# A change to a kernel

A Trainium2 kernel in raw Bass. Each change is traced through the code before it is run; then its result is given, and at the end why.

## The inputs

From the reference program:

~~~python
kernel_name = 'mk_adj_ffn_d1_adj_r2_4bbfc5'
~~~

The reference program's inputs, by name, type and shape:

~~~text
x: float32 [10000, 128]
adj: float32 [10000, 10000]
L0_gnn_item_feat: float32 [10000, 128]
L0_gnn_W_item: float32 [128, 128]
L0_gnn_b_item: float32 [128]
L0_gnn_W_user: float32 [128, 128]
L0_gnn_b_user: float32 [128]
L0_ffn_gate_w: float32 [128, 8]
L0_ffn_gate_b: float32 [8]
L0_ffn_w1: float32 [8, 128, 512]
L0_ffn_b1: float32 [8, 512]
L0_ffn_w2: float32 [8, 512, 128]
L0_ffn_b2: float32 [8, 128]
~~~

## The kernel

This version passes the check below. Parts that the changes do not touch are left out, as marked.

~~~python
from contextlib import ExitStack
import concourse.bass as bass
from concourse import mybir
ALU = mybir.AluOpType
ACT = mybir.ActivationFunctionType
AX = mybir.AxisListType
F32 = mybir.dt.float32
F32R = mybir.dt.float32r
U32 = mybir.dt.uint32
HID = 128
USERS = 10000
ITEMS = 10000
TILES = 4
TP = 125
BLOCK = TILES * TP
BLOCKS = USERS // BLOCK
FULL = ITEMS // 128
REM = ITEMS - FULL * 128
PACK = 3 * REM
CHUNKS = FULL + 1
SIZES = [4] * 19 + [3]
GROUPS = len(SIZES)
FIRST = [sum(SIZES[:g]) for g in range(GROUPS)]
# ... lines 24 to 26 left out
PER_RAW = GROUPS // RAW
PEEL = 4
COUNTED = BLOCKS - 3
EARLY = 2
assert sum(SIZES) == CHUNKS and GMAX <= 4 and BLOCKS * BLOCK == USERS
EXPERTS = 8
FF = 512
FC = FF // 128
CAP = -(-5 * USERS // (4 * EXPERTS))
WHOLE = ((4, 124), (3, 124), (3, 124), (3, 114))
RANK_UNITS = (WHOLE,) * 6 + (((4, 124), (3, 124), (3, 124), (2, 125)), ((4, 122), (4, 122), (3, 102)))
UNIT_SHAPE = [shape for units in RANK_UNITS for shape in units]
UNITS = len(UNIT_SHAPE)
RANK_AT = [sum(len(units) for units in RANK_UNITS[:r]) for r in range(EXPERTS + 1)]
RANK = [r for r, units in enumerate(RANK_UNITS) for _ in units]
UNIT_AT = [sum(t * p for t, p in units[:k]) for units in RANK_UNITS for k in range(len(units))]
UNIT_END = [at + t * p for at, (t, p) in zip(UNIT_AT, UNIT_SHAPE)]
UNIT = max(t * p for t, p in UNIT_SHAPE)
UNITS_E = len(WHOLE)
# ... lines 46 to 58 stand in the diff
HM_RING = 2
REC = 132
C_GATE, C_RSTD, C_NB, C_TOK = 128, 129, 130, 131
NO_TOKEN = 16384
assert COUNTED * BLOCK > EXPERTS * UNIT_END[EARLY - 1]
BEYOND = 1.0e6
ALL_OF_17 = (BLOCKS // 2 - 1) * TILES * 16
ALL_LANDED = BLOCKS // 2 * TILES * 16
EPS = 1e-5
CLIP = 1.0e4
W2 = FC * HID + FC + 1
COLS = {}
# ... lines 71 to 83 stand in the diff
            return ctx.enter_context(nc.sbuf_tensor(name, shape, dt))
        def sem(name):
            return ctx.enter_context(nc.semaphore(name))
        cst_at = -(-nc.sbuf_base // 32) * 32
        cst = sb("cst", [128, NCONST])
        w_user_lo = nc.alloc_sbuf_tensor_at("w_user_lo", [128, HID], F32R, offset=cst_at + 4 * COLS["w_user"][0])
        tri = nc.alloc_sbuf_tensor_at("tri", [TP, TP], F32R, offset=cst_at + 4 * COLS["tri"][0])
        w_user_hi = sb("w_user_hi", [128, HID], F32R)
        def const(name, rows=128):
            a, b = COLS[name]
            return cst[0:rows, a:b]
        ident = const("ident")
        turn_w = cst[:, COLS["ident"][0]:COLS["gate_w"][1]]
        h_hi = sb("h_hi", [128, CHUNKS * HID], F32R)
        h_at = nc.sbuf_base
        h_lo = sb("h_lo", [128, CHUNKS * HID], F32R)
        h_raw = nc.alloc_sbuf_tensor_at("h_raw", [128, CHUNKS * HID], F32, offset=h_at)
        raw_at = nc.sbuf_base
# ... lines 102 to 108 stand in the diff
        rows = sb("rows", [TP, TILES, HID])
        xlT_lo = nc.alloc_sbuf_tensor_at("xlT_lo", [128, BLOCK], F32R, offset=rows_at)
        cols_at = -(-nc.sbuf_base // 32) * 32
        colsT = sb("colsT", [128, BLOCK])
        xlT_hi = nc.alloc_sbuf_tensor_at("xlT_hi", [128, BLOCK], F32R, offset=cols_at)
        gnn = sb("gnn", [128, BLOCK])
        w_item, b_item = gnn[:, 0:HID], gnn[:, HID:2 * HID]
        late = sb("late", [128, 2 * TILES * REC])
# ... lines 117 to 142 left out
        place = sb("place", [TP, TILES, EXPERTS])
        placed = sb("placed", [TP, TILES, EXPERTS])
        pos1 = sb("pos1", [TP, TILES])
        drop = sb("drop", [TP, TILES])
        slotf = sb("slotf", [TP, TILES])
        slot = sb("slot", [TP, 2, TILES], U32)
        tok = sb("tok", [TP, 2, TILES])
# ... lines 150 to 162 stand in the diff
        def tail(rows, ring, *shape):
            n = 1
            for s in shape:
                n *= s
            a = tail_at[0]
            tail_at[0] += ring * n
            assert tail_at[0] <= RAW * GMAX * BLOCK
# ... lines 170 to 175 left out
        weight_slots = -(-tail_at[0] // (GMAX * BLOCK))
        recq = tail(TP, BODY, 4, REC)
        x2q = tail(TP, 2, 4, HID)
        early_slots = -(-tail_at[0] // (GMAX * BLOCK))
# ... lines 180 to 182 left out
        SORT_AT = 16 * HID
        w1_hi, w1_lo = in_h_lo(SORT_AT, FF), in_h_lo(SORT_AT + 2 * FF, FF)
        x2q_hi, x2q_lo = in_h_lo(SORT_AT + 4 * FF, UNIT), in_h_lo(SORT_AT + 4 * FF + 2 * UNIT, UNIT)
        FFN_HIGH = (SORT_AT + 4 * FF + 4 * UNIT - 1) // (GMAX * HID) + 1
        assert FFN_HIGH <= GROUPS - HI_RING
        yT = tail(128, YT_RING, UNIT)
        y, ypos, yneg, ymask = (tail(TP, 1, 4 * HID) for _ in range(4))
# ... lines 190 to 197 stand in the diff
        _, ps_x, _, ps_h0, ps_h1 = bank[2:7]
        TURN = HID + EXPERTS
        ps_turn, ps_turn_last = ([t[0:TP, a:a + 2 * TURN].rearrange("p (j c) -> p j c", j=2) for t, a in pair]
                                 for pair in (((bank[2], 0), (bank[4], 0)),
                                              ((bank[6], 0), (bank[7], 2 * EXPERTS))))
        ps_count = bank[7][0:TP, 0:EXPERTS]
        ps_total = bank[7][0:TP, EXPERTS:2 * EXPERTS]
        ps_h = [ps_h0, ps_h1]
# ... lines 206 to 217 stand in the diff
        items_loaded = [sem(f"items_loaded{i}") for i in range(2)]
        h_product = sem("h_product")
        h_biased = sem("h_biased")
        h_hi_ready = sem("h_hi_ready")
        h_lo_ready = sem("h_lo_ready")
        h_packed = sem("h_packed")
        raw_loaded = [sem(f"raw_loaded{i}") for i in range(RAW)]
        hi_ready = sem("hi_ready")
        lo_ready = sem("lo_ready")
        hi_used = sem("hi_used")
# ... lines 228 to 246 left out
        x1_ready = sem("x1_ready")
        var_ready = sem("var_ready")
        rstd_ready = sem("rstd_ready")
        norm_ready = sem("norm_ready")
        shifted = sem("shifted")
        exp_done = sem("exp_done")
        run_ready = sem("run_ready")
# ... lines 254 to 260 stand in the diff
        w2_loaded = [sem(f"w2_loaded{i}") for i in range(2)]
        recq_loaded = [sem(f"recq_loaded{i}") for i in range(BODY)]
        x2q_ready = sem("x2q_ready")
        x2q_turned = sem("x2q_turned")
        x2q_hi_ready = sem("x2q_hi_ready")
        x2q_lo_ready = sem("x2q_lo_ready")
        w1_hi_ready = sem("w1_hi_ready")
# ... lines 268 to 281 left out
        class Chain:
            def __init__(self, eng, s, per):
                self.eng, self.s, self.per, self.n, self.base = eng, s, per, 0, 0
            def round(self, r):
                assert self.n in (0, self.per), (self.n, self.per)
                self.n, self.base = 0, r * self.per
            def did(self, ins):
                ins.then_inc(self.s, 1)
                self.n += 1
            def link(self, ins):
                self.did(ins)
                self.eng.wait_ge(self.s, self.base + self.n)
        def blocks(eng, body):
            for i in range(PEEL // 2):
                for q in range(2):
                    body(i, q)
            with eng.Fori(PEEL // 2, BLOCKS // 2 - 1) as i:
# ... lines 299 to 307 left out
        def is_last(b, of=1):
            return isinstance(b, int) and b >= BLOCKS - of
# ... lines 310 to 317 left out
        def group_cols(g):
            return SIZES[g] * BLOCK
        def full_cols(g):
            return (SIZES[g] - (g == GROUPS - 1)) * BLOCK
        def loads(b, g):
            extra = 1 if g % RAW == (GROUPS - 1) % RAW else 0
            return (b * (PER_RAW + extra) + g // RAW + 1 + (1 if g == GROUPS - 1 else 0)) * 16
# ... lines 325 to 327 left out
        def wait_on_pool(pool, s, n, cell=0):
            pool.wait_ge(s, n)
            return nc.gpsimd.tensor_tensor(carrier_pool[:, cell:cell + 1], one[:, 0:1], one[:, 0:1], ALU.add)
        block = ctx.enter_context(nc.Block())
        @block.sync
        def _(sp):
            def load_items(g):
# ... lines 335 to 338 left out
                sp.dma_start(items[:, g % 2, 0:b - a], items_t[:, a:b]).then_inc(items_loaded[g % 2], 16)
            def body(i, q):
                b = i * 2 + q
                fixed = isinstance(b, int)
                for g in range(GROUPS):
                    if not fixed or b > 0 or g >= RAW:
                        sp.wait_ge(lo_used, b * GROUPS + g - RAW + 1)
                    last = g == GROUPS - 1
                    n = (SIZES[g] - last) * BLOCK
                    a = FIRST[g] * BLOCK
                    adj_b = adj_m[b] if fixed else adj_m[bass.ds(b, 1), :, :].rearrange("o p n -> (o p) n")
                    sp.dma_start(raw[:, g % RAW, 0:n], adj_b[:, a:a + n],
                                 max_dma_last_dim=16384).then_inc(raw_loaded[g % RAW], 16)
                    if fixed and b == 1 and g == 2:
                        pack_h()
                    if last:
                        rem_b = adj_r[b] if fixed else adj_r[bass.ds(b, 1), :, :].rearrange("o p n -> (o p) n")
                        sp.dma_start(raw[0:PACK, g % RAW, n:n + BLOCK], rem_b).then_inc(raw_loaded[g % RAW], 16)
                    if fixed and b == 0 and g + 2 < GROUPS:
                        load_items(g + 2)
            def pack_h():
                sp.wait_ge(set_up, 8)
                sp.wait_ge(h_lo_ready, GROUPS)
# ... lines 362 to 364 left out
            sp.dma_start(cst[:, :], consts).then_inc(consts_loaded, 16)
            sp.dma_start(gnn[:, 0:2 * HID], item_consts).then_inc(consts_loaded, 16)
# ... lines 367 to 374 left out
            def load_w1(r):
                w1_e = w1[bass.ds(expert[r], 1), :, :].rearrange("o p n -> (o p) n")
# ... lines 377 to 379 left out
            def load_w2(r):
                w2_e = w2[bass.ds(expert[r], 1), :, :].rearrange("o p n -> (o p) n")
# ... lines 382 to 384 left out
            def load_rec(n):
                at, t = expert[RANK[n]] * SLOTS_E + UNIT_AT[n], tiles(n)
# ... lines 387 to 397 left out
                sp.dma_start(recq[0:slot_rows(n), n % BODY, 0:t, :].rearrange("p j c -> p (j c)"),
                             rec_d[bass.ds(at, unit_cols(n)), :].rearrange("(p j) c -> p (j c)", j=t)
                             ).then_inc(recq_loaded[n % BODY], 16)
            def store_last_x1():
                sp.wait_ge(x1_ready, BLOCKS)
                sp.dma_start(out[(BLOCKS - 1) * BLOCK:USERS, :].rearrange("(p j) d -> p j d", j=TILES),
                             rec[:, 1, :, 0:HID]).then_inc(stored, 16)
            sp.wait_ge(lo_used, (BLOCKS - 1) * GROUPS + RAW + weight_slots)
            load_w1(0)
            load_w2(0)
            sp.wait_ge(lo_used, (BLOCKS - 1) * GROUPS + RAW + early_slots)
            for n in range(UNITS):
                r, k = RANK[n], n - RANK_AT[RANK[n]]
                if n == UNITS_E:
                    store_last_x1()
                    sp.wait_ge(order_ready, 2)
                    expert.append(sp.value_load(order_rest[0:1, 1:2], min_val=0, max_val=EXPERTS - 1))
# ... lines 415 to 419 left out
                if n == UNITS_E:
                    load_w2(1)
                    expert.extend(sp.value_load(order_rest[0:1, m:m + 1], min_val=0, max_val=EXPERTS - 1)
# ... lines 423 to 434 left out
        def _(act):
            x_rows = x.rearrange("(r j) d -> r (j d)", j=TILES)
            parts = ((0, 112), (112, TP))
            def load_x(i, q):
                b = i * 2 + q
                for lo, hi in parts:
                    act.dma_start(xb[lo:hi, :, :].rearrange("p j d -> p (j d)"),
# ... lines 442 to 447 stand in the diff
                m = n - HID if g == GROUPS - 1 else n
                last = nc.scalar.copy(h_hi[:, a:a + m], h_raw[:, a:a + m])
                if m < n:
                    last = nc.scalar.copy(h_hi[0:REM, a + m:a + n], h_raw[0:REM, a + m:a + n])
                last.then_inc(h_hi_ready, 1)
            def high(b, g):
                act.wait_ge(raw_loaded[g % RAW], loads(b, g))
                if not isinstance(b, int) or b > 0 or g >= HI_RING:
                    act.wait_ge(hi_used, b * GROUPS + g - HI_RING + 1)
                    act.wait_ge(lo_ready, b * GROUPS + g - HI_RING + 1)
                if g == HI_RING - 1 and (not isinstance(b, int) or b > 0):
                    act.wait_ge(lo_used, b * GROUPS)
# ... lines 460 to 464 left out
            def take_gnn(n, q):
                act.wait_ge(lo_used, (n + 1) * GROUPS)
                if not isinstance(n, int) or n > 0:
                    act.wait_ge(x1_turned, n)
                nc.scalar.activation(gnn[:, 0:BLOCK], acc[q][:, 0:BLOCK], ACT.Relu,
                                     bias=const("b_user")).then_inc(gnn_ready, 1)
            def take_x1(n, q, pairs):
# ... lines 472 to 475 left out
                for half, turned in enumerate(ps_turn_last if is_last(n) else ps_turn):
# ... lines 477 to 486 left out
            def take_xl(b):
# ... lines 488 to 490 left out
                nc.scalar.copy(xlT_hi[:, :], ps_x[:, 0:BLOCK]).then_inc(xlT_ready, 1)
            def exps(m):
                act.wait_ge(shifted, m + 1)
                nc.scalar.activation(ex[:, :, :], lgm[:, :, :], ACT.Exp).then_inc(exp_done, 1)
            def body(i, q):
                b = i * 2 + q
# ... lines 497 to 502 stand in the diff
                        take_gnn(b - 1, 1 - q)
                    if g == 6:
                        normalize_x(b)
                    if g == 7 and (not fixed or b > 1):
                        exps(b - 2)
                    if g == 8 and not is_last(b):
                        act.wait_ge(xl_ready, b + 1)
                        load_x(i + q, 1 - q)
                    if g == 6 and is_last(b):
                        take_x1(b - 1, 0, i + q - 1)
                    if g == 10 and (not fixed or 0 < b < BLOCKS - 1):
                        take_x1(b - 1, 1 - q, i + q - 1)
                    if g == 11 and is_last(b):
# ... lines 516 to 518 left out
                    if g == 13:
                        if not fixed or b > 0:
# ... lines 521 to 524 left out
            nc.scalar.copy(w_user_hi[:, :], const("w_user")).then_inc(w_user_hi_ready, 1)
# ... lines 526 to 597 left out
                    take_mid(at - LAG_MID)
                if has(at, LAG_Y, 3):
                    take_y(at - LAG_Y)
            steps(act, step)
        @block.vector
        def _(dve):
            v = nc.vector
# ... lines 605 to 611 stand in the diff
            gate_b = const("gate_b", TP).rearrange("p (j e) -> p j e", j=TILES)
            def each(t):
                return t[:, :].unsqueeze(2).broadcast_to([TP, TILES, EXPERTS])
            def h_bias(g):
                dve.wait_ge(h_product, g + 1)
                n, a = SIZES[g], FIRST[g] * HID
                m = n - 1 if g == GROUPS - 1 else n
                last = v.tensor_tensor(h_raw[:, a:a + m * HID].rearrange("p (c d) -> p c d", d=HID),
                                       ps_h[g % 2][:, 0:m * HID].rearrange("p (c d) -> p c d", d=HID),
                                       b_item.unsqueeze(1).broadcast_to([128, m, HID]), ALU.add)
                if m < n:
                    last = v.tensor_tensor(h_raw[0:REM, a + m * HID:a + n * HID], ps_h[g % 2][0:REM, m * HID:n * HID],
                                           b_item[0:REM, :], ALU.add)
                last.then_inc(h_biased, 1)
            def h_low(g):
                dve.wait_ge(h_hi_ready, g + 1)
                a, n = FIRST[g] * HID, SIZES[g] * HID
                m = n - HID if g == GROUPS - 1 else n
                last = v.tensor_tensor(h_lo[:, a:a + m], h_raw[:, a:a + m], h_hi[:, a:a + m].bitcast(F32), ALU.subtract)
                if m < n:
                    last = v.tensor_tensor(h_lo[0:REM, a + m:a + n], h_raw[0:REM, a + m:a + n],
                                           h_hi[0:REM, a + m:a + n].bitcast(F32), ALU.subtract)
                last.then_inc(h_lo_ready, 1)
            def low(b, g):
                dve.wait_ge(hi_ready, b * GROUPS + g + 1)
# ... lines 637 to 643 left out
            def variance(rows_of, stats, means, out_var, own_chain, done):
                for j in range(TILES):
                    last = v.bn_stats(stats[:, j, :], rows_of[:, j, 0:HID])
                own_chain.did(last)
# ... lines 648 to 650 left out
                own_chain.link(last)
                v.tensor_scalar(out_var[:, :].unsqueeze(2), means[:, :, 1:2], EPS, None,
                                ALU.add).then_inc(done, 1)
            def x_variance(i, q):
                b = i * 2 + q
                x_chain.round(b)
                dve.wait_ge(x_loaded[q], (i + 1) * 32)
                variance(xb[:, :, :], xst, xmv, xve, x_chain, x_var)
            def x_offset(b):
# ... lines 660 to 662 left out
                v.scalar_tensor_tensor(out=xnb[:, :].unsqueeze(2), in0=xmv[:, :, 0:1], scalar=-1.0,
                                       in1=xrs[:, :].unsqueeze(2), op0=ALU.mult,
                                       op1=ALU.mult).then_inc(x_norm, 1)
            def xl_low(b):
                dve.wait_ge(xlT_ready, b + 1)
                v.tensor_tensor(xlT_lo[:, :], ps_x[:, 0:BLOCK], xlT_hi[:, :].bitcast(F32),
                                ALU.subtract).then_inc(xlT_lo_ready, 1)
            def add_x(n):
                dve.wait_ge(gnn_ready, n + 1)
                dve.wait_ge(xT_loaded, (n + 1) * 16)
                v.tensor_tensor(gnn[:, :], gnn[:, :], xT[:, :], ALU.add).then_inc(x1T_ready, 1)
            def x1_variance(n, q):
                x1_chain.round(n)
                dve.wait_ge(x1_ready, n + 1)
                variance(rec[:, q, :, :], st, mv, ve, x1_chain, var_ready)
            def x1_offset(n, q):
                dve.wait_ge(rstd_ready, n + 1)
                v.scalar_tensor_tensor(out=rec[:, q, :, C_NB:C_NB + 1], in0=mv[:, :, 0:1], scalar=-1.0,
                                       in1=rec[:, q, :, C_RSTD:C_RSTD + 1], op0=ALU.mult,
                                       op1=ALU.mult).then_inc(norm_ready, 1)
            def choose(n, q):
                chain.round(n)
                dve.wait_ge(x1_ready, n + 1)
                dve.wait_ge(rstd_ready, n + 1)
                for half, turned in enumerate(ps_turn_last if is_last(n) else ps_turn):
                    pair = slice(2 * half, 2 * half + 2)
                    chain.link(v.tensor_tensor(lg[:, pair, :], turned[:, :, HID:TURN],
                                               rec[:, q, pair, C_RSTD:C_RSTD + 1].broadcast_to([TP, 2, EXPERTS]),
                                               ALU.mult))
                chain.link(v.tensor_tensor(lg[:, :, :], lg[:, :, :], gate_b, ALU.add))
                chain.did(v.tensor_scalar(tok[:, :, :], tok[:, :, :], float(BLOCK), None, ALU.add))
                chain.link(v.tensor_reduce(mx[:, :], lg[:, :, :], AX.X, ALU.max))
                v.tensor_tensor(lgm[:, :, :], lg[:, :, :], each(mx), ALU.subtract).then_inc(shifted, 1)
            def pick(n):
                dve.wait_ge(shifted, n + 1)
                chain.link(v.scalar_tensor_tensor(out=wmask[:, :, :], in0=lgm[:, :, :], scalar=0.0, in1=rev,
                                                  op0=ALU.is_ge, op1=ALU.mult))
                chain.link(v.tensor_reduce(best[:, :], wmask[:, :, :], AX.X, ALU.max))
                chain.link(v.tensor_tensor(oh[:, :, :], rev, each(best), ALU.is_equal))
                chain.did(v.tensor_copy(run[:, 0, :], oh[:, 0, :]))
# ... lines 703 to 729 stand in the diff
            def by_place(t):
                return t.unsqueeze(2).broadcast_to([1, EXPERTS, EXPERTS])
            def scratch_at(at):
                def scratch(n):
                    at[0] += n
                    return h_raw[0:1, at[0] - n:at[0]]
                return scratch
            def note_landed(link, kept, late_unit, n):
                link(v.tensor_scalar(late_unit, const("unit_end", 1), kept, None, ALU.is_gt))
                v.tensor_scalar(landed_at[:, n:n + UNITS_E], late_unit, float(TILES * 16),
                                float(ALL_OF_17), ALU.mult, ALU.add).then_inc(order_ready, 1)
            def find_first():
                first_chain.round(0)
# ... lines 743 to 746 left out
                dve.wait_ge(hi_used, (BLOCKS - 1) * GROUPS + 5)
                first_chain.link(v.scalar_tensor_tensor(out=key, in0=cut[0:1, :], scalar=float(2 * EXPERTS),
                                                        in1=number, op0=ALU.mult, op1=ALU.add))
                first_chain.link(v.tensor_tensor(more, by_place(key), by_expert(key), ALU.is_ge))
                first_chain.link(v.tensor_reduce(rank, more, AX.X, ALU.add))
                first_chain.link(v.tensor_scalar(leads, rank, float(EXPERTS), None, ALU.is_equal))
                first_chain.did(v.tensor_scalar(lead[:, :], leads, BEYOND, None, ALU.mult))
                first_chain.did(v.tensor_tensor(of_e, leads, number, ALU.mult))
                first_chain.link(v.tensor_tensor(of_n, leads, cut[0:1, :], ALU.mult))
                first_chain.did(v.tensor_reduce(placed_e, of_e, AX.X, ALU.add))
                first_chain.link(v.tensor_reduce(kept, of_n, AX.X, ALU.add))
                first_chain.did(v.tensor_scalar(order[:, 0:1], placed_e, -1.0, float(EXPERTS), ALU.mult, ALU.add))
                note_landed(first_chain.link, kept, scratch(UNITS_E), 0)
            def find_rest():
                rest_chain.round(0)
                scratch = scratch_at([0])
                kept_e, key, rank, placed_e, of_n = (scratch(EXPERTS) for _ in range(5))
                kept = scratch(1)
# ... lines 765 to 772 stand in the diff
                rest_chain.link(v.tensor_tensor(key, key, lead[:, :], ALU.add))
                rest_chain.link(v.tensor_tensor(more, by_place(key), by_expert(key), ALU.is_ge))
                rest_chain.link(v.tensor_reduce(rank, more, AX.X, ALU.add))
                rest_chain.link(v.tensor_tensor(here, by_expert(rank), by_place(number), ALU.is_equal))
                rest_chain.did(v.tensor_tensor(of_e, here, by_expert(number), ALU.mult))
                rest_chain.link(v.tensor_tensor(of_n, here[:, 1, :], cut[0:1, :], ALU.mult))
                rest_chain.did(v.tensor_reduce(placed_e, of_e, AX.X, ALU.add))
                rest_chain.link(v.tensor_reduce(kept, of_n, AX.X, ALU.add))
                rest_chain.did(v.tensor_scalar(order_rest, placed_e, -1.0, float(EXPERTS), ALU.mult, ALU.add))
                note_landed(rest_chain.link, kept, scratch(UNITS_E), UNITS_E)
            def assign(n, q):
                dve.wait_ge(count_done, n + 1)
                dve.wait_ge(run_ready, n + 1)
                chain.link(v.tensor_tensor(place[:, :, :], run[:, :, :].bitcast(F32),
                                           ps_count.unsqueeze(1).broadcast_to([TP, TILES, EXPERTS]), ALU.add))
                chain.link(v.tensor_tensor(placed[:, :, :], place[:, :, :], oh[:, :, :], ALU.mult))
                chain.link(v.tensor_reduce(pos1[:, :], placed[:, :, :], AX.X, ALU.add))
            def settle(n, q):
                chain.did(v.tensor_scalar(over[:, :], pos1[:, :], float(CAP), None, ALU.is_gt))
                chain.did(v.tensor_scalar(base[:, :], best[:, :], -float(SLOTS_E), float(SLOTS - 1),
                                          ALU.mult, ALU.add))
                chain.did(v.tensor_tensor(counts[:, :], counts[:, :].bitcast(F32), run[:, 3, :].bitcast(F32), ALU.add))
                dve.wait_ge(exp_done, n + 1)
                chain.did(v.tensor_reduce(exs[:, :], ex[:, :, :], AX.X, ALU.add))
                chain.link(v.tensor_scalar(rec[:, q, :, C_TOK:C_TOK + 1].bitcast(U32), tok[:, 0, :].unsqueeze(2),
                                           0.0, None, ALU.add))
                chain.did(v.scalar_tensor_tensor(out=drop[:, :], in0=pos1[:, :], scalar=0.5, in1=over[:, :],
                                                 op0=ALU.is_lt, op1=ALU.max))
                chain.did(v.tensor_tensor(slotf[:, :], base[:, :], pos1[:, :], ALU.add))
                chain.link(v.reciprocal(rec[:, q, :, C_GATE:C_GATE + 1], exs[:, :].unsqueeze(2)))
                chain.did(v.scalar_tensor_tensor(out=kept_out[:, q, :], in0=drop[:, :], scalar=-BEYOND,
                                                 in1=tok[:, 1, :], op0=ALU.mult, op1=ALU.add))
                v.scalar_tensor_tensor(out=slot[:, q, :], in0=drop[:, :], scalar=BEYOND,
                                       in1=slotf[:, :], op0=ALU.mult, op1=ALU.add).then_inc(slots_ready, 1)
            def body(i, q):
                b = i * 2 + q
                fixed = isinstance(b, int)
                for g in range(GROUPS):
                    low(b, g)
                    if fixed and b == 0 and g + 1 < GROUPS:
                        h_low(g + 1)
                    if fixed and b == 0 and g + 2 < GROUPS:
                        h_bias(g + 2)
                    if g == 1:
                        x_offset(b)
                    if g == 2 and (not fixed or b > 1):
                        choose(b - 2, q)
                    if g == 3 and (not fixed or b > 1):
                        pick(b - 2)
                    if is_last(b):
                        if g == 4:
# ... lines 824 to 830 stand in the diff
                        if g == 10:
                            pick(b - 1)
                        if g == 11:
                            find_first()
                        if g == 12:
                            assign(b - 1, 0)
                            settle(b - 1, 0)
                    if g == 7 and (not fixed or b > 1):
                        assign(b - 2, q)
                    if g == 8 and (not fixed or b > 1):
                        settle(b - 2, q)
                    if g == 5 and (not fixed or 0 < b < BLOCKS - 1):
                        add_x(b - 1)
# ... lines 844 to 850 stand in the diff
                        xl_low(b)
                    if g == 17 and (not fixed or b < BLOCKS - 1):
                        x_variance(i + q, 1 - q)
                    if g == 19 and fixed and b == 0:
                        dve.wait_ge(h_product, GROUPS)
                        v.memset(rec[:, :, :, :], 0.0)
            v.memset(one[:, :], 1.0).then_inc(set_up, 1)
            v.memset(neghalf[:, :], -0.5).then_inc(set_up, 1)
            dve.wait_ge(consts_loaded, 32)
            v.tensor_copy(tok[:, :, :].rearrange("p a j -> p (a j)"), const("tok", TP)).then_inc(set_up, 1)
            v.tensor_scalar(counts[:, :], const("gate_b", TP)[:, 0:EXPERTS], 0.0, None, ALU.mult).then_inc(set_up, 1)
            v.tensor_copy(tri[:, :], const("tri", TP)).then_inc(set_up, 1)
# ... lines 863 to 865 left out
            v.tensor_tensor(w_user_lo[:, :], const("w_user"), w_user_hi[:, :].bitcast(F32),
                            ALU.subtract).then_inc(w_user_lo_ready, 1)
            for lo, hi in ((32, 64), (64, 128)):
                v.tensor_scalar(h_hi[lo:hi, FULL * HID:CHUNKS * HID], ident[lo:hi, :], 0.0, None,
                                ALU.mult).then_inc(set_up, 1)
            v.memset(colsT[:, 0:HID], 1.0 / HID).then_inc(gate_mean_set, 1)
            dve.wait_ge(gate_mean_done, 1)
            v.tensor_tensor(const("gate_w"), const("gate_w"), ps_x[:, 0:EXPERTS], ALU.subtract).then_inc(gate_centred, 1)
# ... lines 874 to 888 left out
            def gate_and_add(n):
# ... lines 890 to 894 left out
                mask = mask.bitcast(U32)
                if n > 0:
                    dve.wait_ge(yout_ready, n)
                v.tensor_tensor(yf.rearrange("p (j d) -> p j d", j=t),
                                ps_out[0:p, 0:d].rearrange("p (j d) -> p j d", j=t),
                                recq[0:p, r, 0:t, C_GATE:C_GATE + 1].broadcast_to([p, t, HID]),
                                ALU.mult).then_inc(y_gated, 1)
# ... lines 902 to 904 left out
                v.tensor_scalar(mask, yf, 0.0, 0.0, ALU.mult, ALU.not_equal).then_inc(y_parts, 1)
                dve.wait_ge(y_parts, n * 3 + 1)
                v.tensor_tensor(pos, pos, neg, ALU.add).then_inc(y_parts, 1)
# ... lines 908 to 912 left out
                v.tensor_scalar(tokq[0:p, u, 0:t].unsqueeze(2).bitcast(U32), recq[0:p, r, 0:t, C_TOK:C_TOK + 1].bitcast(U32),
                                0, None, ALU.add)
                v.tensor_tensor(yout[0:p, u, 0:t, :], yf.rearrange("p (j d) -> p j d", j=t), recq[0:p, r, 0:t, 0:HID],
                                ALU.add).then_inc(yout_ready, 1)
# ... lines 917 to 942 left out
        def _(pool):
# ... lines 944 to 953 left out
            def scatter(m, q):
                wait_on_pool(pool, slots_ready, m + 1, q)
                for j in range(TILES):
                    p.indirect_dma_start(rec_d, bass.IndirectOffsetOnAxis(ap=slot[:, q, j:j + 1], axis=0),
                                         rec[:, q, j, :], None, bounds_check=SLOTS - 1,
                                         oob_is_err=False).then_inc(scattered[q], 16)
            def pass_on(q):
                for j in range(TILES):
# ... lines 962 to 1011 stand in the diff
                pool.wait_ge(yout_ready, n + 1)
                for j in range(tiles(n)):
                    p.indirect_dma_start(out, bass.IndirectOffsetOnAxis(
                        ap=tokq[0:slot_rows(n), n % YRING, j:j + 1].bitcast(U32), axis=0),
                        yout[0:slot_rows(n), n % YRING, j, :], None, bounds_check=USERS - 1,
                        oob_is_err=False).then_inc(sent[n % YRING], 16)
        @block.tensor
        def _(pe):
# ... lines 1020 to 1029 left out
            def high_part(b, q, g):
                fixed = isinstance(b, int)
                if fixed and b == 0:
                    pe.wait_ge(h_hi_ready, g + 1)
                    pe.wait_ge(h_lo_ready, g + 1)
                elif g == 0 and (not fixed or b > 1):
                    pe.wait_ge(gnn_ready, b - 1)
                pe.wait_ge(hi_ready, b * GROUPS + g + 1)
                for c in range(min(SIZES[g], FULL - FIRST[g])):
                    k = FIRST[g] + c
                    a = a_hi[:, g % HI_RING, c * BLOCK:(c + 1) * BLOCK]
                    nc.tensor.matmul(acc[q][:, 0:BLOCK], h_hi[:, k * HID:(k + 1) * HID], a,
                                     start=(k == 0), stop=False)
                    last = nc.tensor.matmul(acc[q][:, 0:BLOCK], h_lo[:, k * HID:(k + 1) * HID], a,
                                            start=False, stop=False)
                last.then_inc(hi_used, 1)
            def low_part(b, q, g):
                pe.wait_ge(lo_ready, b * GROUPS + g + 1)
                for c in range(min(SIZES[g], FULL - FIRST[g])):
                    k = FIRST[g] + c
                    last = nc.tensor.matmul(acc[q][:, 0:BLOCK], h_hi[:, k * HID:(k + 1) * HID],
                                            a_lo[:, g % RAW, c * BLOCK:(c + 1) * BLOCK],
                                            start=False, stop=False)
                if g == GROUPS - 1:
# ... lines 1054 to 1056 left out
                    last = nc.tensor.matmul(acc[q][:, 0:BLOCK], h_hi[:, FULL * HID:CHUNKS * HID],
                                            a_hi[:, g % HI_RING, c * BLOCK:(c + 1) * BLOCK],
# ... lines 1059 to 1067 left out
            def users(b, q):
                pe.wait_ge(xlT_lo_ready, b + 1)
                nc.tensor.matmul(acc[q][:, 0:BLOCK], w_user_hi[:, :], xlT_hi[:, :], start=False, stop=False)
                nc.tensor.matmul(acc[q][:, 0:BLOCK], w_user_lo[:, :], xlT_hi[:, :], start=False, stop=False)
                nc.tensor.matmul(acc[q][:, 0:BLOCK], w_user_hi[:, :], xlT_lo[:, :], start=False,
                                 stop=False).then_inc(users_done, 1)
            def turn_x1(n):
# ... lines 1075 to 1078 left out
                turned = ps_turn_last if is_last(n) else ps_turn
# ... lines 1080 to 1087 left out
            def total(m):
                pe.wait_ge(run_ready, m + 1)
                nc.tensor.matmul(ps_total, ones, run[:, 3, :], start=True, stop=False)
                nc.tensor.matmul(ps_total, ones, counts[:, :], start=False, stop=True).then_inc(total_done, 1)
            def body(i, q):
                b = i * 2 + q
                fixed = isinstance(b, int)
                for g in range(GROUPS):
                    if fixed and b == 0 and g + 2 < GROUPS:
# ... lines 1097 to 1100 left out
                    elif not fixed or b > 0:
                        low_part(b - 1, 1 - q, GROUPS - 1)
                    if g == 4 and (not fixed or b > 1):
                        if fixed and b == BLOCKS - 2:
                            total(b - 2)
                        count(b - 2)
                    if g == (3 if is_last(b) else 5) and (not fixed or b > 0):
# ... lines 1108 to 1112 left out
                    if is_last(b):
                        if g == 10:
                            count(b - 1)
                        if g >= GROUPS - EARLY:
                            turn_slots(g - GROUPS + EARLY)
# ... lines 1118 to 1161 left out
            nc.tensor.matmul(ps_x[:, 0:EXPERTS], colsT[:, 0:HID], const("gate_w"), start=True,
# ... lines 1163 to 1167 left out
            low_part(BLOCKS - 1, 1, GROUPS - 1)
# ... lines 1169 to 1198 left out
def kernel(x, adj, L0_gnn_item_feat, L0_gnn_W_item, L0_gnn_b_item, L0_gnn_W_user, L0_gnn_b_user,
           L0_ffn_gate_w, L0_ffn_gate_b, L0_ffn_w1, L0_ffn_b1, L0_ffn_w2, L0_ffn_b2):
    import numpy as np
    import concourse.bacc as bacc
    from concourse.bass_utils import run_bass_kernel_spmd
    adj_t = np.asarray(adj).reshape(BLOCKS, TP, TILES, ITEMS).transpose(0, 3, 2, 1)
    adj_m = np.ascontiguousarray(
        adj_t[:, :FULL * 128].reshape(BLOCKS, FULL, 128, TILES, TP).transpose(0, 2, 1, 3, 4)
    ).reshape(BLOCKS, 128, FULL * BLOCK)
    adj_r = np.tile(adj_t[:, FULL * 128:].reshape(BLOCKS, REM, BLOCK), (1, 3, 1))
    consts = np.zeros((128, NCONST), np.float32)
    def put(name, a):
        lo, hi = COLS[name]
        consts[:a.shape[0], lo:hi] = a
    q = np.arange(TP)
    put("ident", np.eye(128, dtype=np.float32))
    put("tri", (q[:, None] < q[None, :]).astype(np.float32))
    put("rev", np.tile((EXPERTS - np.arange(EXPERTS)).astype(np.float32), (TP, TILES)))
    tok = q[:, None] * TILES + np.arange(TILES)[None, :] - BLOCK
    put("tok", np.concatenate([tok, tok + BEYOND], axis=1).astype(np.float32))
    put("w_user", np.asarray(L0_gnn_W_user).T)
# ... lines 1220 to 1234 stand in the diff
        "items_t": np.ascontiguousarray(np.asarray(L0_gnn_item_feat).T),
        "x": np.ascontiguousarray(np.asarray(x)),
        "x_t": np.ascontiguousarray(np.asarray(x).reshape(BLOCKS, TP, TILES, HID).transpose(0, 3, 2, 1)
                                    ).reshape(BLOCKS, HID, BLOCK),
        "consts": consts,
        "item_consts": np.concatenate([np.asarray(L0_gnn_W_item).T, np.tile(np.asarray(L0_gnn_b_item), (128, 1))],
                                      axis=1),
        "w1": np.ascontiguousarray(np.asarray(L0_ffn_w1)),
        "w2": np.concatenate([
# ... lines 1244 to 1249 stand in the diff
           for name, a in arrays.items()]
    rec_d = nc.dram_tensor("records", (SLOTS, REC), F32, kind="Internal").ap()
    out = nc.dram_tensor("out", (USERS, HID), F32, kind="ExternalOutput").ap()
    build(nc, *aps, rec_d, out)
    r = run_bass_kernel_spmd(nc, [arrays], core_ids=[0])
    return r.results[0]["out"]
~~~

## The check

Each version is built for the chip and then run in the instruction-level simulator with its race detector on. The run must end, and the outputs must be finite and agree with the reference within bounds. A version can fail by a data race, a semaphore race, a deadlock, NaN or inf, wrong values, a read of memory that it has not written, or a refusal by the build. The simulator fills memory that was never written with NaN and refuses most reads of bytes that still belong to an earlier tile.

## Change 1, to the kernel above

~~~diff
--- before.py
+++ after.py
@@ -46,13 +46,12 @@
 LEAST_FIRST = -(-COUNTED * BLOCK // EXPERTS)
 MOST = [CAP] + [min(CAP, (USERS - LEAST_FIRST) // r) for r in range(1, EXPERTS)]
 assert all(UNIT_END[RANK_AT[r + 1] - 1] >= MOST[r] for r in range(EXPERTS)) and UNIT <= 512
-RUN = 14
-RUNS = 120
-SLOTS_E = RUNS * RUN
-assert SLOTS_E >= max(UNIT_END)
+BLANKS = 8
+BLANK = -(-max(UNIT_END) // (2 * BLANKS)) * 2
+SLOTS_E = BLANKS * BLANK
 SLOTS = EXPERTS * SLOTS_E
-EDGE = EXPERTS * RUN
-assert max(RUNS, EDGE) <= TP
+BLANK_AT = {(1, 1): 0, (1, 7): 1, (1, 13): 2, (2, 2): 3, (2, 9): 4, (2, 16): 5, (3, 2): 6, (3, 9): 7}
+assert 3 * BLANK >= BLOCK and 6 * BLANK >= 2 * BLOCK and BLANKS * BLANK >= 3 * BLOCK
 BODY = 8
 LAG_IN, LAG_MID, LAG_Y, LAG_OUT = 1, 2, 3, 4
 YRING = YT_RING = 4
@@ -71,13 +70,12 @@
 _at = 0
 for _name, _n in (("ident", HID), ("gate_w", EXPERTS), ("w_user", HID), ("tri", TP), ("rev", TILES * EXPERTS), ("tok", 2 * TILES),
                   ("gate_b", TILES * EXPERTS),
-                  ("run_at", 1), ("run_no", EXPERTS), ("edge_of", EXPERTS),
-                  ("starts", RUNS), ("edge_no", 1), ("edge_at", 1), ("b_user", 1),
+                  ("b_user", 1),
                   ("unit_end", UNITS_E)):
     COLS[_name] = (_at, _at + _n)
     _at += _n
 NCONST = _at
-def build(nc, adj_m, adj_r, items_t, x, x_t, consts, item_consts, w1, w2, rec_d, out):
+def build(nc, adj_m, adj_r, items_t, x, x_t, consts, item_consts, w1, w2, blank, rec_d, out):
     ctx = ExitStack()
     with ctx:
         def sb(name, shape, dt=F32):
@@ -102,7 +100,6 @@
         raw = sb("raw", [128, RAW, GMAX * BLOCK])
         a_lo = nc.alloc_sbuf_tensor_at("a_lo", [128, RAW, GMAX * BLOCK], F32R, offset=raw_at)
         a_hi = sb("a_hi", [128, HI_RING, GMAX * BLOCK], F32R)
-        zeros = h_raw[:, 0:RUN * REC]
         xb = sb("xb", [TP, TILES, HID])
         xT = sb("xT", [128, BLOCK])
         rows_at = -(-nc.sbuf_base // 32) * 32
@@ -150,13 +147,6 @@
         kept_out = sb("kept_out", [TP, 2, TILES], U32)
         over = sb("over", [TP, TILES])
         cut = sb("cut", [TP, EXPERTS])
-        used = sb("used", [RUNS, EXPERTS])
-        clear_runs = sb("clear_runs", [RUNS, EXPERTS], U32)
-        cut_of = sb("cut_of", [EDGE, EXPERTS])
-        begun = h_raw[0:EDGE, RUN * REC:RUN * REC + RUNS]
-        edge, runs_begun, edge_no, edge_slot, taken = (sb(name, [EDGE, 1]) for name in
-                                                       ("edge", "runs_begun", "edge_no", "edge_slot", "taken"))
-        clear_edge = sb("clear_edge", [EDGE, 1], U32)
         base = sb("base", [TP, TILES])
         tail_at = [0]
         rawf = raw[:, :, :].rearrange("p r n -> p (r n)")
@@ -190,8 +180,8 @@
         yout = tail(TP, YRING, 4, HID)
         tokq = tail(TP, YRING, 4)
         order = sb("order", [1, 1], U32)
-        order_rest = clear_runs[0:1, :]
-        lead = used[0:1, :]
+        order_rest = sb("order_rest", [1, EXPERTS], U32)[:, :]
+        lead = sb("lead", [1, EXPERTS])
         landed_at = sb("landed_at", [1, BODY], U32)
         bank = [ctx.enter_context(nc.psum_tensor(f"bank{i}", [128, 512], F32)) for i in range(8)]
         acc = bank[0:2]
@@ -206,12 +196,8 @@
         ps_mid = [bank[0], bank[2], bank[3], bank[1]]
         ps_in, ps_y, ps_out = bank[4], bank[5], bank[6]
         consts_loaded = sem("consts_loaded")
-        zeros_set = sem("zeros_set")
         total_done = sem("total_done")
-        clear_runs_ready = sem("clear_runs_ready")
-        clear_edge_ready = sem("clear_edge_ready")
-        runs_cleared = sem("runs_cleared")
-        edges_cleared = sem("edges_cleared")
+        blanked = sem("blanked")
         scattered = [sem(f"scattered{i}") for i in range(2)]
         passed_on = [sem(f"passed_on{i}") for i in range(2)]
         set_up = sem("set_up")
@@ -254,7 +240,7 @@
         count_done = sem("count_done")
         slots_ready = sem("slots_ready")
         dve_chain = sem("dve_chain")
-        dve_unused_chain = sem("dve_unused_chain")
+        dve_kept_chain = sem("dve_kept_chain")
         x_chain_done = sem("x_chain_done")
         x1_chain_done = sem("x1_chain_done")
         w1_loaded = [sem(f"w1_loaded{i}") for i in range(2)]
@@ -442,6 +428,10 @@
                                   x_rows[bass.ds(b * TP + lo, hi - lo), :]).then_inc(x_loaded[q], 16)
             def load_xT(b):
                 act.dma_start(xT[:, :], x_t[bass.ds(b, 1), :, :].rearrange("o p n -> (o p) n")).then_inc(xT_loaded, 16)
+            def lay_blank(k):
+                slots = rec_d.rearrange("(e r) c -> e r c", e=EXPERTS)[:, k * BLANK:(k + 1) * BLANK, :]
+                act.dma_start(slots.rearrange("e (h r) c -> e h (r c)", h=2),
+                              blank.rearrange("e (h r) c -> e h (r c)", h=2)).then_inc(blanked, 16)
             def h_high(g):
                 act.wait_ge(h_biased, g + 1)
                 a, n = FIRST[g] * HID, SIZES[g] * HID
@@ -497,6 +487,8 @@
                 fixed = isinstance(b, int)
                 for g in range(GROUPS):
                     high(b, g)
+                    if fixed and (b, g) in BLANK_AT:
+                        lay_blank(BLANK_AT[b, g])
                     if fixed and b == 0 and g + 1 < GROUPS:
                         h_high(g + 1)
                     if g == 4 and (not fixed or b > 0):
@@ -605,7 +597,7 @@
             chain = Chain(dve, dve_chain, 23)
             x_chain = Chain(dve, x_chain_done, 2)
             x1_chain = Chain(dve, x1_chain_done, 2)
-            unused_chain = Chain(dve, dve_unused_chain, 9)
+            kept_chain = Chain(dve, dve_kept_chain, 1)
             first_chain = Chain(dve, dve_first_chain, 11)
             rest_chain = Chain(dve, dve_rest_chain, 12)
             rev = const("rev", TP).rearrange("p (j e) -> p j e", j=TILES)
@@ -703,27 +695,10 @@
                 chain.link(v.tensor_tensor(run[:, 1, :], oh[:, 0, :], oh[:, 1, :], ALU.add))
                 chain.link(v.tensor_tensor(run[:, 2, :], run[:, 1, :].bitcast(F32), oh[:, 2, :], ALU.add))
                 v.tensor_tensor(run[:, 3, :], run[:, 2, :].bitcast(F32), oh[:, 3, :], ALU.add).then_inc(run_ready, 1)
-            def find_unused():
+            def find_kept():
                 dve.wait_ge(total_done, 1)
-                unused_chain.round(0)
-                unused_chain.link(v.tensor_scalar(cut[:, :], ps_total, float(CAP), None, ALU.min))
-                unused_chain.did(v.tensor_scalar(used[:, :], cut[0:RUNS, :], const("run_at", RUNS), BEYOND,
-                                                 ALU.is_gt, ALU.mult))
-                unused_chain.link(v.tensor_tensor(cut_of[:, :], cut[0:EDGE, :], const("edge_of", EDGE), ALU.mult))
-                unused_chain.link(v.tensor_reduce(edge[:, :], cut_of[:, :], AX.X, ALU.add))
-                v.tensor_tensor(clear_runs[:, :], used[:, :], const("run_no", RUNS),
-                                ALU.add).then_inc(clear_runs_ready, 1)
-            def find_edges():
-                dve.wait_ge(hi_used, (BLOCKS - 1) * GROUPS + 4)
-                unused_chain.link(v.tensor_scalar(begun[:, :], const("starts", EDGE), edge[:, :], None, ALU.is_lt))
-                unused_chain.link(v.tensor_reduce(runs_begun[:, :], begun[:, :], AX.X, ALU.add))
-                unused_chain.did(v.tensor_scalar(edge_no[:, :], runs_begun[:, :], float(RUN), const("edge_no", EDGE),
-                                                 ALU.mult, ALU.add))
-                unused_chain.link(v.tensor_scalar(edge_slot[:, :], runs_begun[:, :], float(RUN),
-                                                  const("edge_at", EDGE), ALU.mult, ALU.add))
-                unused_chain.link(v.tensor_tensor(taken[:, :], edge[:, :], edge_no[:, :], ALU.is_gt))
-                v.scalar_tensor_tensor(out=clear_edge[:, :], in0=taken[:, :], scalar=BEYOND,
-                                       in1=edge_slot[:, :], op0=ALU.mult, op1=ALU.add).then_inc(clear_edge_ready, 1)
+                kept_chain.round(0)
+                kept_chain.link(v.tensor_scalar(cut[:, :], ps_total, float(CAP), None, ALU.min))
             number = rev[0:1, 0, :]
             def by_expert(t):
                 return t.unsqueeze(1).broadcast_to([1, EXPERTS, EXPERTS])
@@ -765,8 +740,6 @@
                 more, here, of_e = (scratch(EXPERTS * EXPERTS).rearrange("p (a b) -> p a b", a=EXPERTS)
                                     for _ in range(3))
                 dve.wait_ge(total_done, 2)
-                dve.wait_ge(runs_cleared, EXPERTS * 16)
-                dve.wait_ge(edges_cleared, 16)
                 rest_chain.link(v.tensor_scalar(kept_e, ps_total[0:1, :], float(CAP), None, ALU.min))
                 rest_chain.link(v.scalar_tensor_tensor(out=key, in0=kept_e, scalar=float(2 * EXPERTS),
                                                        in1=number, op0=ALU.mult, op1=ALU.add))
@@ -824,7 +797,6 @@
                             add_x(b - 1)
                         if g == 6:
                             x1_variance(b - 1, 0)
-                            find_edges()
                         if g == 9:
                             x1_offset(b - 1, 0)
                             choose(b - 1, 0)
@@ -844,7 +816,7 @@
                     if g == 10 and (not fixed or 0 < b < BLOCKS - 1):
                         x1_variance(b - 1, 1 - q)
                     if g == 12 and fixed and b == BLOCKS - 2:
-                        find_unused()
+                        find_kept()
                     if g == 13 and (not fixed or 0 < b < BLOCKS - 1):
                         x1_offset(b - 1, 1 - q)
                     if g == 12:
@@ -962,50 +934,26 @@
                     p.indirect_dma_start(out, bass.IndirectOffsetOnAxis(ap=kept_out[:, q, j:j + 1], axis=0),
                                          rec[:, q, j, 0:HID], None, bounds_check=USERS - 1,
                                          oob_is_err=False).then_inc(passed_on[q], 16)
-            def set_zeros():
-                pool.wait_ge(hi_used, (BLOCKS - 1) * GROUPS + 4)
-                p.memset(zeros[0:TP, :], 0.0).then_inc(zeros_set, 1)
-                pool.wait_ge(zeros_set, 1)
-                p.memset(zeros[0:TP, :].rearrange("p (r c) -> p r c", c=REC)[:, :, C_TOK:C_TOK + 1].bitcast(U32),
-                         NO_TOKEN).then_inc(zeros_set, 1)
-                pool.wait_ge(zeros_set, 2)
-            def clear_edges():
-                pool.wait_ge(clear_edge_ready, 1)
-                p.indirect_dma_start(rec_d, bass.IndirectOffsetOnAxis(ap=clear_edge[:, :], axis=0),
-                                     zeros[0:EDGE, 0:REC], None, bounds_check=SLOTS - 1,
-                                     oob_is_err=False).then_inc(edges_cleared, 16)
-            def clear_slots():
-                pool.wait_ge(clear_runs_ready, 1)
-                for e in range(EXPERTS):
-                    p.indirect_dma_start(rec_d.rearrange("(n r) c -> n (r c)", r=RUN),
-                                         bass.IndirectOffsetOnAxis(ap=clear_runs[:, e:e + 1], axis=0),
-                                         zeros[0:RUNS, :], None, bounds_check=SLOTS // RUN - 1,
-                                         oob_is_err=False).then_inc(runs_cleared, 16)
             def body(i, q):
                 b = i * 2 + q
                 fixed = isinstance(b, int)
                 if not fixed or b > 0:
                     x1_scale(b - 1, 1 - q)
-                if is_last(b):
-                    set_zeros()
-                    clear_slots()
-                    clear_edges()
-                    pool.wait_ge(slots_ready, b - 1)
-                    pass_on(q)
-                    pool.wait_ge(edges_cleared, 16)
-                    pool.wait_ge(runs_cleared, EXPERTS * 16)
+                if fixed and 1 < b < PEEL:
+                    pool.wait_ge(blanked, (b - 1) * 3 * 16)
                 if not fixed or b > 1:
                     scatter(b - 2, q)
-                if not fixed or 1 < b < BLOCKS - 1:
                     pass_on(q)
+                if fixed and b == PEEL - 1:
+                    pool.wait_ge(blanked, BLANKS * 16)
                 if not fixed or b < BLOCKS - 1:
                     x_scale(b + 1)
             pool.wait_ge(set_up, 8)
             x_scale(0)
             blocks(pool, body)
             scatter(BLOCKS - 2, 0)
+            pass_on(0)
             x1_scale(BLOCKS - 1, 1)
-            pass_on(0)
             scatter(BLOCKS - 1, 1)
             pool.wait_ge(stored, 16)
             for n in range(UNITS):
@@ -1220,15 +1168,10 @@
     put("gate_w", np.asarray(L0_ffn_gate_w))
     put("gate_b", np.tile(np.asarray(L0_ffn_gate_b), (TP, TILES)))
     e = np.arange(EXPERTS)
-    put("run_at", (np.arange(RUNS) * RUN).astype(np.float32)[:, None])
-    put("run_no", (e[None, :] * (SLOTS_E // RUN) + np.arange(RUNS)[:, None]).astype(np.float32))
-    r = np.arange(EDGE)
-    put("edge_of", (r[:, None] // RUN == e[None, :]).astype(np.float32))
-    put("starts", np.tile((np.arange(RUNS) * RUN).astype(np.float32), (EDGE, 1)))
-    put("edge_no", (r % RUN - RUN).astype(np.float32)[:, None])
-    put("edge_at", (r // RUN * SLOTS_E + r % RUN - RUN).astype(np.float32)[:, None])
     put("unit_end", np.minimum(UNIT_END[:UNITS_E], CAP)[None, :].astype(np.float32))
     put("b_user", np.asarray(L0_gnn_b_user).reshape(HID, 1))
+    blank = np.zeros((EXPERTS, BLANK, REC), np.float32)
+    blank.view(np.uint32)[:, :, C_TOK] = NO_TOKEN
     arrays = {
         "adj_m": adj_m,
         "adj_r": adj_r,
@@ -1244,6 +1187,7 @@
             np.asarray(L0_ffn_w2).reshape(EXPERTS, FC, 128, HID).transpose(0, 2, 1, 3).reshape(EXPERTS, 128, FC * HID),
             np.asarray(L0_ffn_b1).reshape(EXPERTS, FC, 128).transpose(0, 2, 1),
             np.asarray(L0_ffn_b2).reshape(EXPERTS, HID, 1)], axis=2),
+        "blank": blank,
     }
     nc = bacc.Bacc("TRN2", target_bir_lowering=False, num_devices=1)
     aps = [nc.dram_tensor(name, a.shape, mybir.dt.from_np(a.dtype), kind="ExternalInput").ap()
~~~

### Trace

1. Hunks in order:
 - Constants: `RUN`, `RUNS`, `EDGE` go; `BLANKS`, `BLANK`, `BLANK_AT` come; `SLOTS_E` changes.
 - `COLS` loses six tables; `build` gains the DRAM input `blank`.
 - `zeros`, `used`, `clear_runs`, `cut_of`, `begun`, the edge tiles and `clear_edge` go; `order_rest` and `lead` get tiles of their own.
 - Semaphores: `zeros_set` and four clearing ones go, `blanked` comes. `dve_unused_chain` becomes `dve_kept_chain`.
 - Scalar: `lay_blank(k)` copies `blank` into `rec_d`, issued from `body` by `BLANK_AT`.
 - Vector: `find_kept` replaces `find_unused` and `find_edges`; `find_rest` loses two waits.
 - Pool: the clearing functions go, `blanked` waits come, and `pass_on` moves behind `scatter`.
 - Host: the tables go and `blank` is built.

2. Sizes. `WHOLE` ends at 496 + 372 + 372 + 342 = 1582. The other two shapes end at 496 + 372 + 372 + 250 = 1490 and 488 + 488 + 306 = 1282. `BLANK` is ceil(1582 / 16) * 2 = 198, so `SLOTS_E` is 1584 and `SLOTS` is 12672. The assertions read 594 >= 500, 1188 >= 1000 and 1584 >= 1500. `CAP` is 1563. Every row a unit loads lies below 1584 and gets a blank.

3. Does the new slot arithmetic address the same layout? `base` is `12671 - 1584 * best` with `best = 8 - e`; adding `pos1` gives `1584 * e + pos1 - 1`. Block 0 can reach row 499 of an expert, blocks 0 and 1 row 999, blocks 0 to 2 row 1499. Blanks 0..2 cover rows 0..593, blanks 0..5 rows 0..1187, all eight rows 0..1583. The coverage matches if each wait names the right DMAs.

4. Is the copy legal? The destination is `[8, 2, 99*132]`, with 13068 contiguous floats in the last dim, 52272 bytes. The source has the same view of a contiguous (8, 198, 132) array. Both are DRAM and fp32, on the Activation queue. Descriptors are few, far from 65,535. The token word 16384 as fp32 bits is a finite subnormal, and the copy does not cast. Legal.

5. Vector chain. `Chain(dve, dve_kept_chain, 1)` has one `link`: increment to 1, wait for 1. `cut` is complete before `find_first` or `find_rest` reads `cut[0:1, :]`. `total_done` reaches 1 from `total(b - 2)` at b = 18, g = 4, and `find_kept` runs at b = 18, g = 12. No cycle there.

6. Removed waits. `find_rest` waited for the clears because its scratch began at `h_raw[0:1, 0]`, inside `zeros`, and because `order_rest` was a view of `clear_runs`. With the memset, the indirect clears and those aliases gone, no such reader remains. `find_first` keeps its `hi_used` wait. `lead` is written by `first_chain.did` and read by a later `rest_chain` operation on the same engine, with linked waits on `dve_first_chain` after the write. `order_rest` is written before `order_ready` reaches 2. SBUF: constants lose 135 columns, and the new tiles cost less than the removed ones. That place is clean.

7. `pass_on`. For b >= 2 it now follows `scatter(b - 2, q)`, whose `wait_on_pool(pool, slots_ready, m + 1, q)` covers `kept_out` as well, because `kept_out` is written before the `slots_ready` instruction. That writer is on the same in-order vector engine, with the intervening chain as before. `pass_on(0)` after `scatter(BLOCKS - 2, 0)` handles block 18. No block is passed on twice.

8. Now the count on `blanked`. The Scalar engine issues blanks 0, 1, 2 at (1,1), (1,7), (1,13), blanks 3, 4, 5 at (2,2), (2,9), (2,16), and blanks 6, 7 at (3,2), (3,9). Each does `.then_inc(blanked, 16)` on the one semaphore. No printed Scalar line waits for `blanked`.
 Pool at b = 2 runs `x1_scale(1, 1)`, then `pool.wait_ge(blanked, 48)`, then `scatter(0, 0)`. At b = 3 it waits for 96 before `scatter(1, 1)`, and after `pass_on` for 128.

9. Could something keep blank 3 from being issued before the wait for 48 is met? Blank 3 follows `high(2, 2)`, which waits for `raw_loaded`, `hi_used` and `lo_ready` from the adjacency pipeline, none tied to `blanked` or to `scatter(0)`. The inner lines of `x1_scale` are left out. It needs the x1 statistics of block 1, which `x1_variance(b - 1, 1 - q)` makes at g = 10 of block 2, after `take_x1` at Scalar (2,10). So blanks 3 and 4 are normally issued by then: five DMAs, 80 possible increments, against a wait for 48.

10. Does issue order on the Activation queue save the count? The Trainium skill's page "DMA: Bandwidth & Descriptors" says completion is not FIFO per issuing engine, and warns that two DMAs in flight sharing one semaphore let a later DMA's early engine completions fill an earlier one's count. Its rule for k makes this sharper: the slowest dim is 8 on both sides, so k = 8 and the sequencer writes the other 8 increments at once. Five issued blanks give 40 immediately, and 8 of the 40 real completions are enough for 48. Nothing says these belong to blanks 0..2.

11. Is time a cover? Blank 2 is issued at (1,13) and the wait is most of a block later, so data probably lands in time in a simulated schedule. That is timing, not an order. The wait for 96 has the same fault: blanks 6 and 7 are free to be in flight. Only the wait for 128 equals the whole total. The consequence is that a late blank in rows 0..593 may overwrite records scattered by block 0.

12. Contrast with neighbours: `x_loaded[q]`, `raw_loaded[g % RAW]`, `recq_loaded[n % BODY]` and `scattered[q]` each use a semaphore per slot, and the old `runs_cleared` was waited for only at its total of 128. `blanked` is the one with partial totals and further increments pending that no edge holds back.

13. Weighing. Sizes, operands, chains, aliases and output rows close. The intermediate waits on `blanked` at 48 and 96 can be met by increments of later blanks, on any schedule, since no edge holds the later DMAs back. The dependent data conflict in `rec_d` is the same fault one step on. The forecast is a semaphore race at the wait for 48. The remaining doubt is whether the detector counts DMAs of one queue as completing in order.

Verdict before the run: it fails with a semaphore race (chance of passing: 30 in 100).

### Result

The version failed with a semaphore race.

~~~text
SemaphoreRace: Pool (I-4814) waits for semaphore $102 blanked >= 48, which can be met by Activation (I-1307) (incremented it to 16), Activation (I-1341) (incremented it to 32), Activation (I-1375) (incremented it to 48) and also by Activation (I-1375) (incremented it to 48), Activation (I-1415) (incremented it to 64), Activation (I-1459) (incremented it to 80): on hardware the wait may pass after either.
~~~

## Trying a fix

Steps 8 to 10 found this fault: Pool I-4814 waits for `blanked` >= 48, and Activation I-1415 and I-1459, blanks 3 and 4, can supply counts meant for I-1307 and I-1341. Each group awaited needs its own semaphore, awaited at its full total; the 96 wait likewise.

~~~diff
--- before.py
+++ after.py
@@ -198,5 +198,5 @@
         consts_loaded = sem("consts_loaded")
         total_done = sem("total_done")
-        blanked = sem("blanked")
+        blanked = [sem(f"blanked{i}") for i in range(3)]
         scattered = [sem(f"scattered{i}") for i in range(2)]
         passed_on = [sem(f"passed_on{i}") for i in range(2)]
@@ -432,5 +432,5 @@
                 slots = rec_d.rearrange("(e r) c -> e r c", e=EXPERTS)[:, k * BLANK:(k + 1) * BLANK, :]
                 act.dma_start(slots.rearrange("e (h r) c -> e h (r c)", h=2),
-                              blank.rearrange("e (h r) c -> e h (r c)", h=2)).then_inc(blanked, 16)
+                              blank.rearrange("e (h r) c -> e h (r c)", h=2)).then_inc(blanked[k // 3], 16)
             def h_high(g):
                 act.wait_ge(h_biased, g + 1)
@@ -941,10 +941,10 @@
                     x1_scale(b - 1, 1 - q)
                 if fixed and 1 < b < PEEL:
-                    pool.wait_ge(blanked, (b - 1) * 3 * 16)
+                    pool.wait_ge(blanked[b - 2], 3 * 16)
                 if not fixed or b > 1:
                     scatter(b - 2, q)
                     pass_on(q)
                 if fixed and b == PEEL - 1:
-                    pool.wait_ge(blanked, BLANKS * 16)
+                    pool.wait_ge(blanked[2], (BLANKS - 6) * 16)
                 if not fixed or b < BLOCKS - 1:
                     x_scale(b + 1)
~~~

Blanks 0..2, 3..5 and 6..7 now count on separate semaphores, awaited at 48, 48 and 32. Each wait equals its semaphore's whole total, so no foreign increment can meet it. Pool passes them in order before scatters 0, 1 and 2. Two semaphores are added where change 1 removed more. The remaining risk is a second fault hidden by the first, in `rec_d` or among the removed waits at the last block; it looks small. Chance of passing: 80 in 100.

The patched version passed the check.

The run confirms that the three semaphores remove the reported race; the patched version was not run on a chip. The patch cures the fault: each wait now asks for its semaphore's full total. It gives up nothing of the change, and later blanks can still overlap the first scatters. The try says that each group "needs its own semaphore", which is too strict: one semaphore would also do if the later blanks were ordered after the wait, or after the completions that it counts. The split at 96 stands by the same rule, but no run tested it alone. The printed code shows no other place to mend.

## Why change 1 failed

Among DMA increments, one that a wait does not count is safe only when it is ordered after the wait or after the increments that the wait counts. For the wait for 48, blanks 3 and 4 were ordered after neither. The Trainium skill's page "DMA: Bandwidth & Descriptors" gives the ground: completion is not FIFO per issuing engine. Before the change, the clears were awaited only at full totals, on `runs_cleared` and `edges_cleared`.

On a chip the result could be wrong: Pool may scatter block 0's records, and a late blank may then overwrite them. How often timing would expose this is not run.

The trace in hindsight. Steps 8 to 10 decided it. Step 6 is false where it says "constants lose 135 columns": `run_at`, `run_no`, `edge_of`, `starts`, `edge_no` and `edge_at` make 1 + 8 + 8 + 120 + 1 + 1 = 139. The space finding stands. Step 13 goes too far with "on any schedule": where blanks 0 to 2 land before the later ones are issued, as step 11 allows, their own increments meet the wait. The race needs only that another order is possible.

Step 9 rested partly on the left-out body of `x1_scale`; the message confirms that increments up to 80 can come before the wait passes. The doubt in step 13, whether the checker takes DMAs of one queue as completing in order, is settled: it does not here. The ambiguous wait for 96 is gone from the patched version, where `blanked[1]` gets exactly 48, but no message named it. The overwrite of step 11 has no run of its own.

To carry over. When new DMAs share one semaphore and a consumer waits for a partial total, check that every later DMA on that semaphore is ordered after the wait, or after the completions that the wait counts. Otherwise the count does not tell which copies have landed, even on one issuing queue.
